# A change to a kernel

A Trainium2 kernel in raw Bass. Each change is traced through the code before it is run; then its result is given, and at the end why.

## The inputs

The reference program's inputs, by name, type and shape:

~~~text
x: float32 [8, 256, 256]
ctx_1024: float32 [8, 256, 256]
L0_attn_Wqkv: float32 [768, 256]
L0_attn_bqkv: float32 [768]
L0_attn_Wo: float32 [256, 256]
L0_attn_bo: float32 [256]
L0_xattn_Wq: float32 [256, 256]
L0_xattn_bq: float32 [256]
L0_xattn_Wk: float32 [256, 256]
L0_xattn_bk: float32 [256]
L0_xattn_Wv: float32 [256, 256]
L0_xattn_bv: float32 [256]
L0_xattn_gamma: float32 [256]
L0_xattn_beta: float32 [256]
L0_ffn_w_router: float32 [256, 8]
L0_ffn_wi: float32 [8, 256, 1024]
L0_ffn_wo: float32 [8, 1024, 256]
~~~

## The kernel

This version passes the check below. Parts that the changes do not touch are left out, as marked.

~~~python
from contextlib import ExitStack
import concourse.bass as bass
from concourse import mybir
F32 = mybir.dt.float32
BF16 = mybir.dt.bfloat16
U32 = mybir.dt.uint32
ALU = mybir.AluOpType
ACT = mybir.ActivationFunctionType
AX = mybir.AxisListType.X
P = 128
B, T, D = 8, 256, 256
H, HD, WIN = 16, 16, 64
C = D // P
STEP_B = 2
ST = STEP_B * T
STEPS = B // STEP_B
TT = ST // P
QT = T // P
NT = B * QT
G = H // 4
# ... lines 21 to 25 left out
E, TOPK, CAP, F = 8, 2, 160, 1024
GROUPS = 2
GT = NT // GROUPS
SLOTS = GROUPS * CAP
FC = F // P
FULL = SLOTS // P
REST = SLOTS - FULL * P
# ... lines 33 to 64 stand in the diff
    return WORK_JOBS[seg[0] + seg[1] if seg[0] == "Y1" else seg[0]]
XB = 6
# ... lines 67 to 74 left out
class WorkTurns:
    def __init__(self):
        self.local = {}
        self.total = {}
# ... lines 79 to 85 stand in the diff
                    self.local[(name, seg, j)] = (b, count[b])
                    count[b] += 1
# ... lines 88 to 90 left out
        name, it = phase
# ... lines 92 to 97 left out
def wait(eng, sem, value):
    if not isinstance(value, int) or value > 0:
        eng.wait_ge(sem, value)
def attention_and_experts(nc: bass.Bass, a, out):
    turns = WorkTurns()
    with ExitStack() as ctx:
        def sb(name, shape, dt=F32):
            return ctx.enter_context(nc.sbuf_tensor(name, shape, dt))
        def sem(name):
            return ctx.enter_context(nc.semaphore(name))
# ... lines 108 to 110 left out
        pv = ctx.enter_context(nc.psum_tensor("pv", [P, 512], F32))
# ... lines 112 to 118 left out
        wqkvT = sb("wqkvT", [P, C, 3 * D])
        woT = sb("woT", [P, C, D])
        wc = {n: sb(f"w{n}_c", [P, C, D]) for n in "qkv"}
        bias_rows = sb("bias_rows", [4 * C, P])
        bias = sb("bias", [P, 2, 2 * C])
# ... lines 124 to 128 left out
        xres = sb("xres", [P, NT, D])
        xin = sb("xin", [P, TT, D])
        ctxin = sb("ctxin", [P, TT, D])
        xb = sb("xb", [P, TT, D])
        xT = sb("xT", [P, C, ST])
        fq = {"s": sb("fq_s", [P, C, ST]), "c": sb("fq_c", [P, C, ST])}
# ... lines 135 to 141 stand in the diff
        for i, key in enumerate(("sq", "sk", "cq", "ck")):
            stack[key] = arena[:, i * ARENA_U:(i + 1) * ARENA_U].bitcast(BF16).rearrange("p (h t) -> p h t", h=H)
# ... lines 144 to 152 left out
        ynT = sb("ynT", [P, C, T])
# ... lines 154 to 157 left out
        lnv = sb("lnv", [P, QT])
        newton = sb("newton", [P, QT])
# ... lines 160 to 166 stand in the diff
        onesb = sb("onesb", [P, P], BF16)
# ... lines 168 to 182 stand in the diff
        put = sb("put", [P, GROUPS * TOPK * GT], U32)
# ... lines 184 to 191 left out
        assert at <= 4 * ARENA_U
# ... lines 193 to 199 stand in the diff
        y_dram = nc.dram_tensor("expert_y", [E * SLOTS + 1, D], F32).ap()
        cleared = sem("cleared"); zeros_ready = sem("zeros_ready"); routed = sem("routed")
        diff_ready = sem("diff_ready"); expd_ready = sem("expd_ready"); choice_ready = sem("choice_ready")
        counted = sem("counted"); put_done = sem("put_done"); got_sem = [sem(f"got{i}") for i in range(NT // QT)]
# ... lines 204 to 208 left out
        out_ready = sem("out_ready"); out_stored = [sem(f"out_stored{i}") for i in range(2)]
        w_in = sem("w_in"); w_in2 = sem("w_in2"); x_in = sem("x_in"); ctx_in = sem("ctx_in")
# ... lines 211 to 213 left out
        nat_full = [sem(f"nat_full{i}") for i in range(2)]
        nat_free = [sem(f"nat_free{i}") for i in range(2)]
        byk_full = [sem(f"byk_full{i}") for i in range(2)]
        pv_full = sem("pv_full")
# ... lines 218 to 224 stand in the diff
        m_stored = sem("m_stored"); m_rows = sem("m_rows")
        exp_ready = sem("exp_ready")
        x1_ready = sem("x1_ready"); x2_ready = sem("x2_ready")
        x2_free = sem("x2_free")
        var_ready = sem("var_ready"); rstd_ready = sem("rstd_ready"); lnv_ready = sem("lnv_ready")
        dve_seq = sem("dve_seq"); pool_seq = sem("pool_seq")
# ... lines 231 to 253 stand in the diff
                eng.wait_ge(work_free[b], n + 1)
# ... lines 255 to 265 left out
        def _(sp):
# ... lines 267 to 276 left out
            for dst, src in ((bv["s"], a["L0_attn_bqkv"][2 * D:3 * D]), (bv["c"], a["L0_xattn_bv"]), (bo, a["L0_attn_bo"]),
                             (gamma, a["L0_xattn_gamma"]), (beta, a["L0_xattn_beta"])):
                sp.dma_start(dst[:, :], src.partition_broadcast(P)).then_inc(w_in, 16)
            for i in range(1, STEPS):
                sp.dma_start(xres[:, i * TT:(i + 1) * TT, :], x_v[:, i * TT:(i + 1) * TT, :]).then_inc(x_in, 16)
            for n in "qkv":
# ... lines 283 to 325 stand in the diff
                wait(sp, m_rows, were_loaded)
# ... lines 327 to 334 stand in the diff
                sp.dma_start(wi[i], wi_v[:, bass.ds(e, 1), :, :].rearrange("p e c f -> p (e c) f")).then_inc(wi_in[i], 16)
                sp.dma_start(wo[i], wo_v[:, bass.ds(e, 1), :, :].rearrange("p e c f -> p (e c) f")).then_inc(wo_in[i], 16)
# ... lines 337 to 366 left out
        def _(pe):
            def work_job(phase, seg, j, emit):
                b, n = turns.at(phase, seg, j)
                wait(pe, work_free[b], n)
                emit(work[b]).then_inc(work_full[b], 1)
            def transposes(bank, srcs):
                for i, src in enumerate(srcs):
                    last = nc.tensor.transpose(bank[:, i * P:(i + 1) * P], src, ident[:, :])
                return last
            def by_feature(bank, w, m):
                for c in range(C):
                    last = nc.tensor.matmul(bank[:, :], w[:, c, m * P:(m + 1) * P], xT[:, c, :], start=(c == 0), stop=(c == C - 1))
                return last
            def by_token(bank, w, t0):
                for t in range(2):
                    for c in range(C):
                        last = nc.tensor.matmul(bank[:, t * D:(t + 1) * D], xT[:, c, (t0 + t) * P:(t0 + t + 1) * P], w[:, c, :],
                                                start=(c == 0), stop=(c == C - 1))
                return last
            def chunks_in(phase, seg, src):
                for c in range(C):
                    work_job(phase, seg, c, lambda bank: transposes(bank, [src[:, t, c * P:(c + 1) * P] for t in range(TT)]))
            pe.wait_ge(consts, 1)
            pe.wait_ge(w_in, 16 * W_LOADS)
            for m in range(8):
# ... lines 392 to 412 stand in the diff
                    pe.wait_ge(w_in2, 16 * 4)
                chunks_in(ph, seg, ctxin)
                emptied(pe, ph, seg, 0, 1)
                for m in range(C):
                    work_job(ph, seg, C + m, lambda bank: by_feature(bank, wc["k"], m))
# ... lines 418 to 429 stand in the diff
                w = mask.shape[2]
                for i, (lhsT, rhs) in enumerate(pairs):
                    last = nc.tensor.matmul(bank[:, i * w:(i + 1) * w], lhsT, rhs, start=False, stop=(i == len(pairs) - 1))
# ... lines 433 to 440 stand in the diff
                k1 = t0 + T - mq1[layer].shape[2]
                banks = [(mq0[layer], range(4 * g, 4 * g + 4), t0, t0)]
                banks += [(mq1[layer], range(4 * g + 2 * n, 4 * g + 2 * n + 2), t0 + P, k1) for n in range(2)]
                for i, (mask, heads, q0, k0) in enumerate(banks):
                    job = 3 * g + i
# ... lines 446 to 448 left out
            def M(ph, seg, step, layer, b):
                pe.wait_ge(mp_ready, unit(step, layer, b) + 1)
                def rows(bank):
                    o = bank[:, :].bitcast(BF16)
                    for t in range(QT):
                        last = nc.tensor.transpose(o[:, t * P:(t + 1) * P], mp[:, t, :], identb[:, :])
# ... lines 455 to 466 stand in the diff
                        cols, src = ((0, KEYS0[layer]), (0, KEYS0[layer])) if kt == 0 else ((P, T), (256, 384))
                        last = nc.tensor.matmul(pv[32 * j:32 * j + 32, cols[0]:cols[1]], vone[layer][:, b * QT + kt, h, :],
                                                probs[:, g % 2, j, src[0]:src[1]], start=(kt == 0), stop=(kt == QT - 1),
                                                skip_group_check=True)
                last.then_inc(pv_full, 1)
            def T_(ph, seg, step, layer, b, g):
                q, k = stack[layer + "q"], stack[layer + "k"]
# ... lines 474 to 487 stand in the diff
                    product_v(ph, step, U, layer, b, g - 1)
                if g == G - 1:
# ... lines 490 to 496 stand in the diff
                    work_job(ph, seg, QT, lambda bank: transposes(
                        bank, [fq["c"][:, c, b * T + t * P:b * T + (t + 1) * P] for t in range(QT) for c in range(C)]))
            def Y2(ph, seg, step, layer, b):
# ... lines 500 to 504 left out
                def project(bank):
                    for t in range(QT):
                        for c in range(C):
                            last = nc.tensor.matmul(bank[:, t * D:(t + 1) * D], ynT[:, c, t * P:(t + 1) * P], woT[:, c, :],
                                                    start=(c == 0), stop=(c == C - 1))
                    return last
                work_job(ph, seg, 0, project)
            def R(ph, seg, step, layer, b):
# ... lines 513 to 516 left out
                def router(bank):
                    for t in range(QT):
                        for c in range(C):
                            last = nc.tensor.matmul(bank[:, t * 8:(t + 1) * 8], x2T[:, c, t * P:(t + 1) * P], wr[:, c, :],
                                                    start=(c == 0), stop=(c == C - 1))
# ... lines 522 to 536 stand in the diff
                wait(pe, ex_free[b], n)
                emit(banks8[b]).then_inc(ex_full[b], 1)
# ... lines 539 to 541 left out
                    def emit(bank):
                        for t in range(FULL + 1):
                            n = P if t < FULL else REST
                            mm = nc.tensor.transpose(bank[:, t * P:t * P + n], xe[i][0:n, t, c * P:(c + 1) * P], ident[0:n, 0:n])
                        return mm
# ... lines 547 to 550 left out
                    def emit(bank):
                        for c in range(C):
                            mm = nc.tensor.matmul(bank[:, 0:SLOTS], wi[i][:, c, f * P:(f + 1) * P], xeT[i][:, c, :],
                                                  start=(c == 0), stop=(c == C - 1))
                        return mm
# ... lines 556 to 561 left out
                    def emit(bank):
                        for f in range(FC):
                            mm = nc.tensor.matmul(bank[:, 0:D], hT[i][:, f, t * P:(t + 1) * P], wo[i][:, f, :],
                                                  start=(f == 0), stop=(f == FC - 1))
                        return mm
# ... lines 567 to 586 left out
        def _(act):
            nc.scalar.preload_act_table_set("natural_log_exp_and_others")
            def take(phase, seg, j, emit):
                b, n = turns.at(phase, seg, j)
                act.wait_ge(work_full[b], n + 1)
                return emit(work[b]).then_inc(work_free[b], 1)
            def copy_out(phase, seg, j, dst, cols=512):
                take(phase, seg, j, lambda bank: nc.scalar.activation(dst, bank[:, 0:cols] if dst.ndim == 2 else
                     bank[:, 0:cols].rearrange("p (a b) -> p a b", a=dst.shape[1]), ACT.Copy))
            def xT_out(ph, seg):
                for c in range(C):
                    copy_out(ph, seg, c, xT[:, c, :])
            def f_out(phase, seg, j, dst, part, func, bias, scale):
                def emit(bank):
                    nc.scalar.activation(dst, bank[:, :], func, bias=bias, scale=scale)
                    return nc.scalar.activation(part, bank[:, :], func, bias=bias, scale=scale)
                take(phase, seg, j, emit)
# ... lines 604 to 643 stand in the diff
                    if i < 2:
# ... lines 645 to 652 left out
            def rstd_of(number):
                act.wait_ge(var_ready, number + 1)
# ... lines 655 to 671 stand in the diff
                b, n = expert_turn(job, it)
                act.wait_ge(ex_full[b], n + 1)
                emit(banks8[b]).then_inc(ex_free[b], 1)
# ... lines 675 to 692 left out
        def _(dve):
# ... lines 694 to 702 left out
            def split23(dst, f, rest, last_sem, before):
                wait(dve, last_sem, before)
                link(V.tensor_tensor(rest, f, dst[0], ALU.subtract))
                link(V.tensor_copy(dst[1], rest))
                V.tensor_tensor(dst[2], rest, dst[1], ALU.subtract).then_inc(last_sem, 1)
            bk, n = turns.at(("pro", 0), ("W",), 8)
            dve.wait_ge(work_full[bk], n + 1)
            by_col = work[bk][:, 0:4 * C].rearrange("p (l m) -> p l m", l=2)
# ... lines 711 to 723 stand in the diff
                    v = vone[layer][:, 2 * n:2 * n + 2, :, 0:HD]
# ... lines 725 to 728 left out
                    else:
# ... lines 730 to 742 stand in the diff
                    job = 3 * g + i
                    bank = nat[job % 2]
                    dve.wait_ge(nat_full[job % 2], U * 6 + job // 2 + 1)
# ... lines 746 to 751 left out
                    V.tensor_reduce(dst, src, AX, ALU.max, negate=True).then_inc(nat_free[job % 2], 1)
                if g == G - 1:
                    for n in range(2):
                        dve.wait_ge(nat_free[n], (U + 1) * 6)
# ... lines 756 to 768 stand in the diff
                link(V.tensor_scalar(newton[:, :], newton[:, :], -0.5, 1.5, ALU.mult, ALU.add))
# ... lines 770 to 773 left out
            def Y1(ph, seg, step, layer, b):
# ... lines 775 to 785 left out
                dve.wait_ge(work_full[bk], n + 1)
# ... lines 787 to 798 stand in the diff
                dve.wait_ge(xb_ready, step + 1)
# ... lines 800 to 812 stand in the diff
            link(i)
            V.tensor_tensor(diff[:, :, :], top[:, :, :], top[:, :, 0:1].broadcast_to([P, NT, 8]), ALU.subtract).then_inc(diff_ready, 1)
# ... lines 815 to 861 left out
            for n in range(NT // QT):
                dve.wait_ge(got_sem[n], QT * TOPK * 16)
                wait(dve, out_ready, n)
                for k in range(TOPK):
                    for t in range(QT):
                        tile = n * QT + t
                        i = V.scalar_tensor_tensor(out=r[:, t, :], in0=got[:, tile * TOPK + k, :], scalar=gates[:, tile, k:k + 1],
# ... lines 869 to 875 stand in the diff
            seq = [0]
            def link(ins):
# ... lines 878 to 919 left out
            g_.memset(goes_on[:, :].rearrange("p (a b) -> p a b", b=TOPK * GT)[:, :, 0:1], 0.0).then_inc(zeros_ready, 1)
            pool.wait_ge(zeros_ready, 1)
# ... lines 922 to 960 stand in the diff
            for tile in range(NT):
# ... lines 962 to 991 left out
~~~

## The check

Each version is built for the chip and then run in the instruction-level simulator with its race detector on. The run must end, and the outputs must be finite and agree with the reference within bounds. A version can fail by a data race, a semaphore race, a deadlock, NaN or inf, wrong values, a read of memory that it has not written, or a refusal by the build. The simulator fills memory that was never written with NaN and refuses most reads of bytes that still belong to an earlier tile. The race detector takes semaphore waits and drains, with what follows from them, as order. Queue order serves between TensorE's matmuls and transposes, except in the row-tile case below; on another engine it does not order a compute instruction's write after an earlier compute instruction's read, whatever the distance. It also counts as data races, when nothing orders them, two engines on one PSUM bank and 32-partition quadrant, reads included; two matmuls from different row tiles of one tiling mode into one bank and quadrant; and two Pool instructions in which different Q7 cores both read or both write the same 16 partitions, the cores being counted from each operand's start partition. A wait on an engine's compute instruction covers its earlier compute instructions. Most reads of SBUF or PSUM bytes last written under another tensor's name are refused, padding included.

## Change 1, to the kernel above

~~~diff
--- before.py
+++ after.py
@@ -33,32 +33,23 @@
 BAD = 4096.0
 NEG = -3.0e38
 EPS = 1e-5
-PROLOGUE = (
-    [("SF",)] + [("N", "s", 0, g) for g in range(G)] + [("CK",), ("M", "s", 0)]
-    + [("N", "s", 1, 0), ("N", "s", 1, 1), ("T", "s", 0, 0), ("N", "s", 1, 2), ("T", "s", 0, 1), ("N", "s", 1, 3)]
-    + [("T", "s", 0, 2), ("M", "s", 1), ("T", "s", 0, 3), ("Y1", "s", 0), ("T", "s", 1, 0), ("Y2", "s", 0)]
-    + [("T", "s", 1, 1), ("Y3", "s", 0), ("T", "s", 1, 2), ("T", "s", 1, 3), ("Y1", "s", 1), ("CV",), ("Y2", "s", 1)]
-    + [("Y3", "s", 1), ("CQ",)]
+BODY = (
+    [("N", "s", 1, 0), ("N", "s", 1, 1), ("T", "s", 0, 0), ("N", "s", 1, 2), ("T", "s", 0, 1), ("N", "s", 1, 3)]
+    + [("T", "s", 0, 2), ("M", "s", 1), ("T", "s", 0, 3), ("T", "s", 1, 0), ("Y1", "s", 0), ("T", "s", 1, 1)]
+    + [("Y2", "s", 0), ("T", "s", 1, 2), ("Y3", "s", 0), ("L3", "s", 0), ("T", "s", 1, 3), ("CQ", "c", 0), ("Y1", "s", 1)]
+    + [("SX",), ("Y2", "s", 1), ("SQ",), ("Y3", "s", 1), ("SK",), ("L3", "s", 1), ("SV",), ("CQ", "c", 1), ("XB",)]
+    + [("N", "c", 0, g) for g in range(G)] + [("N", "c", 1, 0), ("M", "c", 0), ("N", "c", 1, 1), ("N", "c", 1, 2)]
+    + [("T", "c", 0, 0), ("N", "c", 1, 3), ("T", "c", 0, 1), ("N", "s", 0, 0), ("M", "c", 1), ("T", "c", 0, 2)]
+    + [("N", "s", 0, 1), ("T", "c", 0, 3), ("T", "c", 1, 0), ("Y1", "c", 0), ("N", "s", 0, 2), ("T", "c", 1, 1)]
+    + [("L1", "c", 0), ("N", "s", 0, 3), ("T", "c", 1, 2), ("L2", "c", 0), ("M", "s", 0), ("T", "c", 1, 3)]
+    + [("CK",), ("Y1", "c", 1), ("R", "c", 0), ("L1", "c", 1), ("CV",), ("L2", "c", 1), ("R", "c", 1)]
 )
-LOOP = (
-    [("SF",)] + [("N", "c", 0, g) for g in range(G)] + [("N", "c", 1, 0), ("M", "c", 0)]
-    + [("N", "c", 1, g) for g in range(1, G)] + [("T", "c", 0, 0), ("M", "c", 1), ("T", "c", 0, 1)]
-    + [("T", "c", 0, 2), ("T", "c", 0, 3), ("Y1", "c", 0)]
-    + [("N", "s", 0, 0), ("N", "s", 0, 1), ("T", "c", 1, 0), ("N", "s", 0, 2), ("T", "c", 1, 1), ("N", "s", 0, 3)]
-    + [("R", "c", 0), ("T", "c", 1, 2), ("M", "s", 0), ("T", "c", 1, 3), ("Y1", "c", 1)]
-    + [("N", "s", 1, 0), ("N", "s", 1, 1), ("T", "s", 0, 0), ("N", "s", 1, 2), ("T", "s", 0, 1), ("N", "s", 1, 3)]
-    + [("R", "c", 1), ("T", "s", 0, 2), ("M", "s", 1), ("T", "s", 0, 3), ("Y1", "s", 0), ("T", "s", 1, 0), ("Y2", "s", 0)]
-    + [("T", "s", 1, 1), ("Y3", "s", 0), ("T", "s", 1, 2), ("T", "s", 1, 3), ("Y1", "s", 1), ("CK",), ("Y2", "s", 1)]
-    + [("CV",), ("Y3", "s", 1), ("CQ",)]
-)
-EPILOGUE = (
-    [("N", "c", 0, g) for g in range(G)] + [("N", "c", 1, 0), ("M", "c", 0)]
-    + [("N", "c", 1, g) for g in range(1, G)] + [("T", "c", 0, 0), ("M", "c", 1), ("T", "c", 0, 1)]
-    + [("T", "c", 0, 2), ("T", "c", 0, 3), ("Y1", "c", 0)]
-    + [("T", "c", 1, 0), ("T", "c", 1, 1), ("R", "c", 0), ("T", "c", 1, 2), ("T", "c", 1, 3), ("Y1", "c", 1)]
-    + [("R", "c", 1)]
-)
-WORK_JOBS = {"SF": 8, "CK": 4, "CV": 2, "CQ": 4, "M": 1, "Y1s": 2, "Y1c": 3, "Y2": 1, "Y3": 1, "R": 2, "W": 9}
+def for_next(seg):
+    return seg[0] in ("SX", "SQ", "SK", "SV", "XB", "CK", "CV") or seg[0:3] in (("N", "s", 0), ("M", "s", 0))
+PROLOGUE = [("SX",), ("SQ",), ("SK",), ("SV",), ("XB",), ("CK",), ("CV",)] + [("N", "s", 0, g) for g in range(G)] + [("M", "s", 0)]
+LOOP = BODY
+EPILOGUE = [seg for seg in BODY if not for_next(seg)]
+WORK_JOBS = {"SX": 2, "SQ": 2, "SK": 2, "SV": 2, "CK": 4, "CV": 2, "CQ": 2, "M": 1, "Y1s": 2, "Y1c": 3, "Y2": 1, "Y3": 1, "R": 2, "W": 9}
 WB = 2
 W_LOADS = 10
 def jobs_of(seg):
@@ -79,7 +70,7 @@
         for name, plan in (("pro", [("W",)] + PROLOGUE), ("loop", LOOP), ("epi", EPILOGUE)):
             n, count = 0, [0] * WB
             for seg in plan:
-                if seg[0] in ("N", "T"):
+                if seg[0] in ("N", "T", "XB", "L1", "L2", "L3"):
                     continue
                 for j in range(jobs_of(seg)):
                     b = n % WB
@@ -135,7 +126,8 @@
         fk = sb("fk", [P, C, ST])
         resq = sb("resq", [P, ST])
         resk = sb("resk", [P, ST])
-        parts = {"q": sb("parts_q", [P, C, 3, ST], BF16), "k": sb("parts_k", [P, C, 3, ST], BF16)}
+        parts = {k: sb(f"parts_{k}", [P, C, 3, ST], BF16) for k in ("sq", "cq", "k")}
+        parts["sk"] = parts["ck"] = parts["k"]
         arena = sb("arena", [P, 4 * H * ST // 2])
         ARENA_U = H * ST // 2
         stack = {}
@@ -160,7 +152,7 @@
         eps = sb("eps", [P, 1])
         x1 = sb("x1", [P, TT, D])
         x2 = sb("x2", [P, QT, D])
-        x2T = sb("x2T", [P, C, T])
+        x2T = ynT
         logits = sb("logits", [P, NT, E])
         iota_e = sb("iota_e", [P, E])
         tri = sb("tri", [P, P], BF16)
@@ -168,15 +160,13 @@
         NM = GROUPS * E * TOPK * GT
         goes_on = sb("goes_on", [P, NM])
         gbase = sb("gbase", [P, GROUPS, TOPK * GT])
-        top = sb("top", [P, NT, 8])
-        topi = sb("topi", [P, NT, 8], U32)
-        diff = sb("diff", [P, NT, 8])
-        expd = sb("expd", [P, NT, 8])
+        top, topi, diff, expd = (fk[:, 0, i * NT * 8:(i + 1) * NT * 8].rearrange("p (t e) -> p t e", e=8) for i in range(4))
+        topi = topi.bitcast(U32)
         esum = sb("esum", [P, NT])
         gates = sb("gates", [P, NT, TOPK])
         idxf = sb("idxf", [P, NT, TOPK])
         choice = sb("choice", [P, NM], BF16)
-        before = sb("before", [P, NM])
+        before = fk[:, 1, 0:NM]
         pos = sb("pos", [P, GROUPS, TOPK * GT])
         slot = sb("slot", [P, GROUPS, TOPK * GT])
         late = sb("late", [P, GROUPS, TOPK * GT])
@@ -193,7 +183,7 @@
         YE = FULL * D + P
         ye = [xb[:, :, :].rearrange("p a b -> p (a b)")[:, 0:YE], ctxin[:, :, :].rearrange("p a b -> p (a b)")[:, 0:YE]]
         got = arena[:, 0:NT * TOPK * D].rearrange("p (n d) -> p n d", d=D)
-        zeros = sb("zeros", [P, D])
+        zeros = sb("zeros", [P, D // 2])
         part_dram = {k: nc.dram_tensor(f"part_{k}", [D, 3, ST], BF16).ap() for k in ("sq", "sk", "cq", "ck")}
         m_dram = nc.dram_tensor("m_rows", [MR, H, T], BF16).ap()
         x_dram = nc.dram_tensor("expert_x", [E * SLOTS, D], F32).ap()
@@ -218,7 +208,8 @@
         yT_ready = sem("yT_ready")
         xin_ready = sem("xin_ready"); xb_ready = sem("xb_ready")
         split = {"q": sem("split_q"), "k": sem("split_k")}
-        stored = {"q": sem("stored_q"), "k": sem("stored_k")}
+        stored = {k: sem(f"stored_{k}") for k in ("sq", "cq", "k")}
+        stored["sk"] = stored["ck"] = stored["k"]
         stacked = {k: sem(f"stacked_{k}") for k in ("sq", "sk", "cq", "ck")}
         v_ready = sem("v_ready")
         mp_ready = sem("mp_ready")
@@ -231,23 +222,29 @@
         done = sem("done")
         def unit(step, layer, b):
             return step * 4 + (b if layer == "s" else 2 + b)
+        EXP0, PV0, YT0 = 2, 2, 1
+        def q_splits(step, layer, b=0):
+            if layer == "s":
+                return 0 if isinstance(step, int) else (step * 3 - 1) * C
+            return (step * 3 + 1 + (b if isinstance(step, int) else 2 * b)) * C
+        def k_splits(step, layer):
+            return (step * 2 + (0 if layer == "s" else 1)) * C
         def norms_before(step, layer, b):
             return step * 6 + (b if layer == "s" else 2 + 2 * b)
         def walk(handlers, fori):
-            def run(plan, phase, s_step, c_step):
+            def run(plan, phase, step, following):
                 for seg in plan:
                     f = handlers.get(seg[0])
                     if f is not None:
-                        step = c_step if len(seg) > 1 and seg[1] == "c" else s_step
-                        f(phase, seg, step, *seg[1:])
-            run(PROLOGUE, ("pro", 0), 0, 0)
+                        f(phase, seg, following if for_next(seg) else step, *seg[1:])
+            run(PROLOGUE, ("pro", 0), None, 0)
             with fori(0, STEPS - 1) as it:
                 if "begin" in handlers:
                     handlers["begin"]()
-                run(LOOP, ("loop", it), it + 1, it)
+                run(LOOP, ("loop", it), it, it + 1)
             if "begin" in handlers:
                 handlers["begin"]()
-            run(EPILOGUE, ("epi", 0), STEPS, STEPS - 1)
+            run(EPILOGUE, ("epi", 0), STEPS - 1, None)
         def emptied(eng, phase, seg, *jobs):
             for j in jobs:
                 b, n = turns.at(phase, seg, j)
@@ -283,43 +280,48 @@
                 sp.dma_start(wc[n][:, :, :], a[f"L0_xattn_W{n}"].rearrange("(c p) n -> p c n", p=P)).then_inc(w_in2, 16)
             sp.dma_start(wr[:, :, :], a["L0_ffn_w_router"].rearrange("(c p) e -> p c e", p=P)).then_inc(w_in2, 16)
             sp.wait_ge(zeros_ready, 1)
-            sp.dma_start(x_dram.rearrange("(n p) d -> p n d", p=P),
-                         zeros[:, :].unsqueeze(1).broadcast_to([P, E * SLOTS // P, D])).then_inc(cleared, 16)
-            sp.dma_start(y_dram[E * SLOTS:E * SLOTS + 1, :], zeros[0:1, :]).then_inc(cleared, 16)
+            sp.dma_start(x_dram.rearrange("(p n) (a d) -> p (n a) d", p=P, a=2),
+                         zeros[:, :].unsqueeze(1).broadcast_to([P, E * SLOTS // P * 2, D // 2])).then_inc(cleared, 16)
+            sp.dma_start(y_dram[E * SLOTS:E * SLOTS + 1, :].rearrange("o (a d) -> o a d", a=2),
+                         zeros[0:1, :].unsqueeze(1).broadcast_to([1, 2, D // 2])).then_inc(cleared, 16)
             ctx_v = a["ctx_1024"].rearrange("b (t p) d -> p (b t) d", p=P)
             part_v = {k: v.rearrange("(h r) s t -> r s h t", r=HD) for k, v in part_dram.items()}
             def held(*values):
                 for v in values:
-                    if not isinstance(v, int):
+                    if v is not None and not isinstance(v, int):
                         sp.compute_val(v)
                 return values
-            def stack_side(layer, side, step, waits):
+            def stack_side(layer, side, step, n_split, n_loads, tokens, free):
                 key = layer + side
-                n_before = step * 2 + (0 if layer == "s" else 1)
-                was_loaded, is_split, is_stored = held(step * (6 * 16), (n_before + 1) * C, (n_before + 1) * 16)
-                waits = [(s, held(v)[0]) for s, v in waits]
-                sp.wait_ge(split[side], is_split)
-                wait(sp, stacked[key], was_loaded)
-                sp.dma_start(part_dram[key].rearrange("(c p) s t -> p c s t", p=P), parts[side][:, :, :, :])\
-                    .then_inc(stored[side], 16)
-                for s, v in waits:
-                    wait(sp, s, v)
-                sp.wait_ge(stored[side], is_stored)
+                *is_split, is_stored, is_free = held(*(n_split + c + 1 for c in range(C)), (n_loads + 1) * (C * 16), free)
+                t0, t1 = tokens
+                if is_free is not None:
+                    sp.wait_ge(pv_full, is_free)
+                for c in range(C):
+                    sp.wait_ge(split[side], is_split[c])
+                    sp.dma_start(part_dram[key][c * P:(c + 1) * P, :, t0:t1], parts[key][:, c, :, t0:t1]).then_inc(stored[key], 16)
+                sp.wait_ge(stored[key], is_stored)
                 slots = Q_SLOTS if side == "q" else K_SLOTS
                 for i, part in enumerate(slots):
-                    sp.dma_start(stack[key][i * HD:(i + 1) * HD, :, :], part_v[key][:, part, :, :])\
+                    sp.dma_start(stack[key][i * HD:(i + 1) * HD, :, t0:t1], part_v[key][:, part, :, t0:t1])\
                         .then_inc(stacked[key], 16)
-            def unit_used(layer, step):
-                return [(pv_full, (unit(step, layer, 1) - 4 + 1) * G)]
-            def SF(ph, seg, step):
+            def last_use(layer, step):
+                if isinstance(step, int) and step == 0:
+                    return None
+                return PV0 + (unit(step, layer, 1) - 4 + 1) * G
+            def SX(ph, seg, step):
                 sp.dma_start(ctxin[:, :, :], ctx_v[:, bass.ds(step * TT, TT), :]).then_inc(ctx_in, 16)
-                stack_side("s", "q", step, unit_used("s", step))
+            def SQ(ph, seg, step):
+                stack_side("s", "q", step, q_splits(step, "s"), step, (0, ST), last_use("s", step))
+            def SK(ph, seg, step):
                 if isinstance(step, int):
                     emptied(sp, ph, ("W",), 6, 7)
-                stack_side("s", "k", step, [])
-            def CQ(ph, seg, step):
-                stack_side("c", "k", step, unit_used("c", step))
-                stack_side("c", "q", step, [])
+                stack_side("s", "k", step, k_splits(step, "s"), step * 2, (0, ST), last_use("s", step))
+            def CK(ph, seg, step):
+                stack_side("c", "k", step, k_splits(step, "c"), step * 2 + 1, (0, ST), last_use("c", step))
+            def CQ(ph, seg, step, layer, b):
+                stack_side("c", "q", step, q_splits(step, "c", b), step * STEP_B + b, (b * T, (b + 1) * T),
+                           PV0 + (unit(step, "s", 0) + 1) * G)
             def M(ph, seg, step, layer, b):
                 were_loaded, are_stored = held(unit(step, layer, b) * 16, unit(step, layer, b) * 16 + 16)
                 emptied(sp, ph, seg, 0)
@@ -327,8 +329,8 @@
                 sp.dma_start(m_dram.rearrange("m h t -> (m h) t"), mT[:, :]).then_inc(m_stored, 16)
                 sp.wait_ge(m_stored, are_stored)
                 sp.dma_start(stack[layer + "q"][KR:KR + MR, :, b * T:(b + 1) * T], m_dram).then_inc(m_rows, 16)
-            walk({"SF": SF, "CQ": CQ, "M": M}, sp.Fori)
-            sp.wait_ge(pv_full, 2 * B * G)
+            walk({"SX": SX, "SQ": SQ, "SK": SK, "CK": CK, "CQ": CQ, "M": M}, sp.Fori)
+            sp.wait_ge(pv_full, PV0 + 2 * B * G)
             wi_v = a["L0_ffn_wi"].rearrange("e (c p) f -> p e c f", p=P)
             wo_v = a["L0_ffn_wo"].rearrange("e (c p) d -> p e c d", p=P)
             def load_weights(e, i):
@@ -392,21 +394,24 @@
                 work_job(("pro", 0), ("W",), m,
                          lambda bank: transposes(bank, [arena[:, m * D + c * P:m * D + (c + 1) * P] for c in range(C)]))
             work_job(("pro", 0), ("W",), 8, lambda bank: nc.tensor.transpose(bank[:, 0:4 * C], bias_rows[:, :], ident[0:4 * C, 0:4 * C]))
-            def SF(ph, seg, step):
+            def SX(ph, seg, step):
                 if isinstance(step, int):
                     pe.wait_ge(x_in, 16)
                 else:
                     pe.wait_ge(xin_ready, step)
                 chunks_in(ph, seg, xin)
+            def SQ(ph, seg, step):
                 if isinstance(step, int):
                     emptied(pe, ph, ("W",), 6, 7)
-                emptied(pe, ph, seg, 0, 1)
+                emptied(pe, ph, ("SX",), 0, 1)
                 for m in range(C):
-                    work_job(ph, seg, C + m, lambda bank: by_feature(bank, wqkvT, m))
+                    work_job(ph, seg, m, lambda bank: by_feature(bank, wqkvT, m))
+            def SK(ph, seg, step):
                 for m in range(C):
-                    work_job(ph, seg, 2 * C + m, lambda bank: by_feature(bank, wqkvT, C + m))
+                    work_job(ph, seg, m, lambda bank: by_feature(bank, wqkvT, C + m))
+            def SV(ph, seg, step):
                 for n in range(2):
-                    work_job(ph, seg, 3 * C + n, lambda bank: by_token(bank, wqkvT[:, :, 2 * D:3 * D], 2 * n))
+                    work_job(ph, seg, n, lambda bank: by_token(bank, wqkvT[:, :, 2 * D:3 * D], 2 * n))
             def CK(ph, seg, step):
                 pe.wait_ge(ctx_in, (step + 1) * 16)
                 if isinstance(step, int):
@@ -418,12 +423,18 @@
             def CV(ph, seg, step):
                 for n in range(2):
                     work_job(ph, seg, n, lambda bank: by_token(bank, wc["v"], 2 * n))
-            def CQ(ph, seg, step):
-                pe.wait_ge(x1_ready, (step + 1) * STEP_B)
-                chunks_in(ph, seg, x1)
-                emptied(pe, ph, seg, 0, 1)
-                for m in range(C):
-                    work_job(ph, seg, C + m, lambda bank: by_feature(bank, wc["q"], m))
+            def CQ(ph, seg, step, layer, b):
+                pe.wait_ge(x1_ready, step * STEP_B + b + 1)
+                work_job(ph, seg, 0, lambda bank: transposes(
+                    bank, [x1[:, b * QT + t, c * P:(c + 1) * P] for c in range(C) for t in range(QT)]))
+                emptied(pe, ph, seg, 0)
+                def project(bank):
+                    for m in range(C):
+                        for c in range(C):
+                            last = nc.tensor.matmul(bank[:, m * T:(m + 1) * T], wc["q"][:, c, m * P:(m + 1) * P], xT[:, c, b * T:(b + 1) * T],
+                                                    start=(c == 0), stop=(c == C - 1))
+                    return last
+                work_job(ph, seg, 1, project)
             def bank_scores(bank, full, mask, pairs):
                 n = mask.shape[1] * mask.shape[2]
                 nc.tensor.matmul(bank[:, 0:n], identb[:, :], mask[:, :, :].rearrange("p a b -> p (a b)"), start=True, stop=False)
@@ -433,8 +444,11 @@
                 last.then_inc(full, 1)
             def N(ph, seg, step, layer, b, g):
                 q, k = stack[layer + "q"], stack[layer + "k"]
+                if g == 0 and layer == "c":
+                    pe.wait_ge(stacked["cq"], (step * STEP_B + b + 1) * (6 * 16))
                 if b == 0 and g == 0:
-                    pe.wait_ge(stacked[layer + "q"], (step + 1) * (6 * 16))
+                    if layer == "s":
+                        pe.wait_ge(stacked["sq"], (step + 1) * (6 * 16))
                     pe.wait_ge(stacked[layer + "k"], (step + 1) * (6 * 16))
                 U = unit(step, layer, b)
                 t0 = b * T
@@ -455,12 +469,10 @@
                     return last
                 work_job(ph, seg, 0, rows)
             def product_v(ph, step, U, layer, b, g):
-                pe.wait_ge(exp_ready, U * (3 * G) + 3 * g + 3)
-                if g == 0 and layer == "s":
-                    emptied(pe, ph, ("SF",), 3 * C, 3 * C + 1)
-                elif g == 0:
+                pe.wait_ge(exp_ready, EXP0 + U * (3 * G) + 3 * g + 3)
+                if g == 0 and layer == "c":
                     pe.wait_ge(v_ready, (step + 1) * 2)
-                wait(pe, yT_ready, U * G + g)
+                pe.wait_ge(yT_ready, YT0 - 1 + U * G + g + 1)
                 for kt in range(QT):
                     for j in range(4):
                         h = 4 * g + j
@@ -474,14 +486,13 @@
                 U = unit(step, layer, b)
                 if g == 0:
                     pe.wait_ge(m_rows, U * 16 + 16)
-                    if ph[0] == "pro" and b == 0:
-                        pe.wait_ge(ones_ready, 1)
+                    pe.wait_ge(ones_ready, 1)
                 t0, n0 = b * T, KEYS0[layer]
                 banks = [(mk0[layer], range(4 * g + 2 * n, 4 * g + 2 * n + 2), t0, t0, n0) for n in range(2)]
                 banks.append((mk1[layer], range(4 * g, 4 * g + 4), t0 + P, t0 + P, P))
                 for i, (mask, heads, k0, q0, w) in enumerate(banks):
                     job = 3 * g + i
-                    wait(pe, exp_ready, U * (3 * G) + job - 1)
+                    pe.wait_ge(exp_ready, EXP0 + U * (3 * G) + job - 1)
                     bank_scores(byk[job % 2], byk_full[job % 2], mask,
                                 [(k[0:KR + MR, h, k0:k0 + P], q[0:KR + MR, h, q0:q0 + w]) for h in heads])
                 if g > 0:
@@ -490,7 +501,7 @@
                     product_v(ph, step, U, layer, b, g)
             def Y1(ph, seg, step, layer, b):
                 U = unit(step, layer, b)
-                pe.wait_ge(yT_ready, (U + 1) * G)
+                pe.wait_ge(yT_ready, YT0 + (U + 1) * G)
                 for t in range(QT):
                     work_job(ph, seg, t, lambda bank: transposes(bank, [yT[:, g, t * P:(t + 1) * P] for g in range(G)]))
                 if layer == "c":
@@ -522,15 +533,17 @@
                     return last
                 work_job(ph, seg, 1, router)
             pe.wait_ge(consts, 2)
-            walk({"SF": SF, "CK": CK, "CV": CV, "CQ": CQ, "N": N, "M": M, "T": T_, "Y1": Y1, "Y2": Y2, "Y3": Y3, "R": R}, pe.Fori)
+            pe.sem_inc(pv_full, PV0)
+            walk({"SX": SX, "SQ": SQ, "SK": SK, "SV": SV, "CK": CK, "CV": CV, "CQ": CQ, "N": N, "M": M, "T": T_, "Y1": Y1, "Y2": Y2,
+                  "Y3": Y3, "R": R}, pe.Fori)
             pe.wait_ge(choice_ready, 1)
             pe.wait_ge(consts, 2)
             nc.tensor.matmul(spare[:, 0:NM], tri[:, :], choice[:, :], start=True, stop=True)
             nc.tensor.matmul(spare[:, NM:2 * NM], onesb[:, :], choice[:, :], start=False, stop=True, skip_group_check=True)\
                 .then_inc(counted, 1)
             emptied(pe, ("epi", 0), ("R", "c", 1), 0, 1)
-            pe.wait_ge(exp_ready, 2 * B * 3 * G)
-            pe.wait_ge(yT_ready, 2 * B * G)
+            pe.wait_ge(exp_ready, EXP0 + 2 * B * 3 * G)
+            pe.wait_ge(yT_ready, YT0 + 2 * B * G)
             pe.wait_ge(routed, 1)
             def ex_job(job, it, emit):
                 b, n = expert_turn(job, it)
@@ -604,40 +617,44 @@
             for m in range(8):
                 dst = wqkvT[:, :, m * P:(m + 1) * P] if m < 6 else woT[:, :, (m - 6) * P:(m - 5) * P]
                 copy_out(("pro", 0), ("W",), m, dst, cols=2 * P)
-            def q_step(step, layer):
-                return step * 2 + (0 if layer == "s" else 1)
-            def SF(ph, seg, step):
+            def SX(ph, seg, step):
                 xT_out(ph, seg)
+            def SQ(ph, seg, step):
                 if isinstance(step, int):
                     emptied(act, ph, ("W",), 8)
                     act.wait_ge(consts, 2)
-                wait(act, stored["q"], q_step(step, "s") * 16)
                 for m in range(C):
-                    f_out(ph, seg, C + m, fq["s"][:, m, :], parts["q"][:, m, 0, :], ACT.Identity, bias[:, 0, m:m + 1], 0.25)
-                wait(act, stored["k"], q_step(step, "s") * 16)
+                    f_out(ph, seg, m, fq["s"][:, m, :], parts["sq"][:, m, 0, :], ACT.Identity, bias[:, 0, m:m + 1], 0.25)
+            def SK(ph, seg, step):
+                wait(act, stored["k"], step * 2 * (C * 16))
                 for m in range(C):
-                    f_out(ph, seg, 2 * C + m, fk[:, m, :], parts["k"][:, m, 0, :], ACT.Identity, bias[:, 0, C + m:C + m + 1], 1.0)
+                    f_out(ph, seg, m, fk[:, m, :], parts["sk"][:, m, 0, :], ACT.Identity, bias[:, 0, C + m:C + m + 1], 1.0)
             def CK(ph, seg, step):
                 xT_out(ph, seg)
-                act.wait_ge(stored["k"], q_step(step, "c") * 16)
+                act.wait_ge(stored["k"], (step * 2 + 1) * (C * 16))
                 for m in range(C):
-                    f_out(ph, seg, C + m, fk[:, m, :], parts["k"][:, m, 0, :], ACT.Relu, bias[:, 1, C + m:C + m + 1], 1.0)
-            def CQ(ph, seg, step):
-                xT_out(ph, seg)
-                act.wait_ge(stored["q"], q_step(step, "c") * 16)
-                for m in range(C):
-                    f_out(ph, seg, C + m, fq["c"][:, m, :], parts["q"][:, m, 0, :], ACT.Relu, bias[:, 1, m:m + 1], 0.25)
+                    f_out(ph, seg, C + m, fk[:, m, :], parts["ck"][:, m, 0, :], ACT.Relu, bias[:, 1, C + m:C + m + 1], 1.0)
+            def CQ(ph, seg, step, layer, b):
+                copy_out(ph, seg, 0, xT[:, :, b * T:(b + 1) * T])
+                def emit(bank):
+                    t = slice(b * T, (b + 1) * T)
+                    for m in range(C):
+                        act_in = bank[:, m * T:(m + 1) * T]
+                        nc.scalar.activation(fq["c"][:, m, t], act_in, ACT.Relu, bias=bias[:, 1, m:m + 1], scale=0.25)
+                        last = nc.scalar.activation(parts["cq"][:, m, 0, t], act_in, ACT.Relu, bias=bias[:, 1, m:m + 1], scale=0.25)
+                    return last
+                take(ph, seg, 1, emit)
             def M(ph, seg, step, layer, b):
                 U = unit(step, layer, b)
                 wait(act, m_stored, U * 16)
                 take(ph, seg, 0, lambda bank: nc.scalar.activation(mT[:, :], bank[0:MR * H, :].bitcast(BF16)[:, 0:T], ACT.Copy))
             def yT_out(U, g):
-                act.wait_ge(pv_full, U * G + g + 1)
+                act.wait_ge(pv_full, PV0 + U * G + g + 1)
                 nc.scalar.activation(yT[:, g, :], pv[:, 0:T], ACT.Copy).then_inc(yT_ready, 1)
             def T_(ph, seg, step, layer, b, g):
                 U = unit(step, layer, b)
                 n0 = KEYS0[layer]
-                wait(act, pv_full, U * G + g - 1)
+                act.wait_ge(pv_full, PV0 + U * G + g - 1)
                 for i in range(3):
                     job = 3 * g + i
                     act.wait_ge(byk_full[job % 2], U * 6 + job // 2 + 1)
@@ -655,17 +672,19 @@
                 nc.scalar.activation(lnv[:, :], mv[:, :, 1], ACT.Ln, bias=eps[:, :]).then_inc(lnv_ready, 1)
                 act.wait_ge(lnv_ready, number + 1)
                 nc.scalar.activation(rstd[:, :], lnv[:, :], ACT.Exp, scale=-0.5).then_inc(rstd_ready, 1)
-            def Y1(ph, seg, step, layer, b):
-                if layer == "c":
-                    for i in range(2):
-                        rstd_of(norms_before(step, layer, b) + i)
-            def Y3(ph, seg, step, layer, b):
+            def L3(ph, seg, step, layer, b):
                 rstd_of(norms_before(step, layer, b))
+            def L1(ph, seg, step, layer, b):
+                rstd_of(norms_before(step, layer, b))
+            def L2(ph, seg, step, layer, b):
+                rstd_of(norms_before(step, layer, b) + 1)
             def Y2(ph, seg, step, layer, b):
                 copy_out(ph, seg, 0, ynT[:, :, :])
             def R(ph, seg, step, layer, b):
                 copy_out(ph, seg, 0, x2T[:, :, :])
-            walk({"SF": SF, "CK": CK, "CQ": CQ, "M": M, "T": T_, "Y1": Y1, "Y2": Y2, "Y3": Y3, "R": R}, act.Fori)
+            act.sem_inc(exp_ready, EXP0)
+            act.sem_inc(yT_ready, YT0)
+            walk({"SX": SX, "SQ": SQ, "SK": SK, "CK": CK, "CQ": CQ, "M": M, "T": T_, "L1": L1, "L2": L2, "L3": L3, "Y2": Y2, "R": R}, act.Fori)
             act.wait_ge(diff_ready, 1)
             nc.scalar.activation(expd[:, :, :], diff[:, :, :], ACT.Exp).then_inc(expd_ready, 1)
             def ex_take(job, it, emit):
@@ -711,13 +730,9 @@
             V.tensor_scalar(bias[:, :, 0:C], by_col[:, :, 0:C], 0.25, None, ALU.mult)
             V.tensor_copy(bias[:, :, C:2 * C], by_col[:, :, C:2 * C]).then_inc(work_free[bk], 1)
             dve.wait_ge(w_in, 16 * W_LOADS)
-            def q_split(ph, seg, layer, n_before):
-                for m in range(C):
-                    emptied(dve, ph, seg, C + m)
-                    split23([parts["q"][:, m, i, :] for i in range(3)], fq[layer][:, m, :], resq[:, :], split["q"],
-                            n_before * C + m)
             def v_out(ph, seg, j0, layer, step):
-                wait(dve, pv_full, (unit(step, layer, 1) - 4 + 1) * G)
+                if not isinstance(step, int):
+                    dve.wait_ge(pv_full, PV0 + (unit(step, layer, 1) - 4 + 1) * G)
                 for n in range(2):
                     b, cnt = turns.at(ph, seg, j0 + n)
                     dve.wait_ge(work_full[b], cnt + 1)
@@ -730,13 +745,21 @@
                         V.tensor_tensor(v, src, bvb, ALU.add).then_inc(work_free[b], 1)
                         emptied(dve, ph, seg, j0 + n)
                         V.tensor_scalar(v, v, 0.0, None, ALU.max).then_inc(v_ready, 1)
-            def SF(ph, seg, step):
-                q_split(ph, seg, "s", step * 2)
-                v_out(ph, seg, 3 * C, "s", step)
+            def SQ(ph, seg, step):
+                for m in range(C):
+                    emptied(dve, ph, seg, m)
+                    split23([parts["sq"][:, m, i, :] for i in range(3)], fq["s"][:, m, :], resq[:, :], split["q"],
+                            q_splits(step, "s") + m)
+            def SV(ph, seg, step):
+                v_out(ph, seg, 0, "s", step)
             def CV(ph, seg, step):
                 v_out(ph, seg, 0, "c", step)
-            def CQ(ph, seg, step):
-                q_split(ph, seg, "c", step * 2 + 1)
+            def CQ(ph, seg, step, layer, b):
+                emptied(dve, ph, seg, 1)
+                t = slice(b * T, (b + 1) * T)
+                for m in range(C):
+                    split23([parts["cq"][:, m, i, t] for i in range(3)], fq["c"][:, m, t], resq[:, 0:T], split["q"],
+                            q_splits(step, "c", b) + m)
             def N(ph, seg, step, layer, b, g):
                 U = unit(step, layer, b)
                 for i in range(3):
@@ -756,13 +779,14 @@
                     wait(dve, m_stored, U * 16)
                     link(V.tensor_copy(mp[:, :, 0:H], negm[:, :, :]))
                     split23([mp[:, :, i * H:(i + 1) * H] for i in range(3)], negm[:, :, :], rm[:, :, :], mp_ready, U)
-            def norm(number, dst_of, last):
+            def moments():
                 for t in range(QT):
                     i = V.bn_stats(stats[:, t, :], r[:, t, :])
                 link(i)
                 for t in range(QT):
                     i = V.bn_aggr(mv[:, t, :], stats[:, t, :])
                 i.then_inc(var_ready, 1)
+            def scaled(number, dst_of, last):
                 dve.wait_ge(rstd_ready, number + 1)
                 link(V.tensor_tensor(newton[:, :], rstd[:, :], rstd[:, :], ALU.mult))
                 link(V.scalar_tensor_tensor(out=newton[:, :], in0=mv[:, :, 1], scalar=EPS, in1=newton[:, :], op0=ALU.add, op1=ALU.mult))
@@ -787,12 +811,16 @@
                 V.scalar_tensor_tensor(out=r[:, :, :], in0=work[bk][:, :].rearrange("p (t d) -> p t d", t=QT), scalar=4.0,
                                        in1=ynat[:, :, :], op0=ALU.mult, op1=ALU.add).then_inc(work_free[bk], 1)
                 emptied(dve, ph, seg, QT)
-                norm(norms_before(step, layer, b), lambda t: r[:, t, :], link)
+                moments()
+            def L1(ph, seg, step, layer, b):
+                scaled(norms_before(step, layer, b), lambda t: r[:, t, :], link)
                 link(V.tensor_tensor(r[:, :, :], r[:, :, :], gamma[:, :].unsqueeze(1).broadcast_to([P, QT, D]), ALU.mult))
                 link(V.tensor_tensor(r[:, :, :], r[:, :, :], beta[:, :].unsqueeze(1).broadcast_to([P, QT, D]), ALU.add))
                 link(V.tensor_tensor(r[:, :, :], r[:, :, :], x1[:, b * QT:(b + 1) * QT, :], ALU.add))
+                moments()
+            def L2(ph, seg, step, layer, b):
                 dve.wait_ge(x2_free, step * STEP_B + b + 1)
-                norm(norms_before(step, layer, b) + 1, lambda t: x2[:, t, :], lambda i: i.then_inc(x2_ready, 1))
+                scaled(norms_before(step, layer, b) + 1, lambda t: x2[:, t, :], lambda i: i.then_inc(x2_ready, 1))
             def Y3(ph, seg, step, layer, b):
                 bk, n = turns.at(ph, seg, 0)
                 dve.wait_ge(work_full[bk], n + 1)
@@ -800,13 +828,16 @@
                 V.tensor_tensor(r[:, :, :], work[bk][:, :].rearrange("p (t d) -> p t d", t=QT), xb[:, b * QT:(b + 1) * QT, :],
                                 ALU.add).then_inc(work_free[bk], 1)
                 emptied(dve, ph, seg, 0)
-                norm(norms_before(step, layer, b), lambda t: x1[:, b * QT + t, :], lambda i: i.then_inc(x1_ready, 1))
+                moments()
+            def L3(ph, seg, step, layer, b):
+                scaled(norms_before(step, layer, b), lambda t: x1[:, b * QT + t, :], lambda i: i.then_inc(x1_ready, 1))
             def R(ph, seg, step, layer, b):
                 bk, n = turns.at(ph, seg, 1)
                 dve.wait_ge(work_full[bk], n + 1)
                 V.tensor_copy(logits[:, bass.ds((step * STEP_B + b) * QT, QT), :],
                               work[bk][:, 0:QT * 8].rearrange("p (t e) -> p t e", t=QT)).then_inc(work_free[bk], 1)
-            walk({"begin": begin, "SF": SF, "CV": CV, "CQ": CQ, "N": N, "Y1": Y1, "Y3": Y3, "R": R}, dve.Fori)
+            walk({"begin": begin, "SQ": SQ, "SV": SV, "CV": CV, "CQ": CQ, "N": N, "Y1": Y1, "L1": L1, "L2": L2, "Y3": Y3, "L3": L3,
+                  "R": R}, dve.Fori)
             emptied(dve, ("epi", 0), ("R", "c", 1), 1)
             for t in range(NT):
                 i = V.max(top[:, t, :], logits[:, t, :])
@@ -869,7 +900,8 @@
                                                    in1=xres[:, tile, :] if k == 0 else r[:, t, :], op0=ALU.mult, op1=ALU.add)
                     link(i)
                 wait(dve, out_stored[n % 2], n // 2 * 16)
-                norm(6 * STEPS + n, lambda t: xin[:, (n % 2) * QT + t, :], lambda i: i.then_inc(out_ready, 1))
+                moments()
+                scaled(6 * STEPS + n, lambda t: xin[:, (n % 2) * QT + t, :], lambda i: i.then_inc(out_ready, 1))
         @block.gpsimd
         def _(pool):
             g_ = nc.gpsimd
@@ -922,39 +954,41 @@
             g_.affine_select(out=tri[:, :], in_=tri[:, :], compare_op=ALU.is_ge, fill=0.0, base=0,
                              pattern=[[1, P]], channel_multiplier=-1).then_inc(consts, 1)
             pool.wait_ge(consts, 2)
-            def k_split(ph, seg, j0, n_before):
+            def k_split(ph, seg, key, j0, n_before):
                 for m in range(C):
                     emptied(pool, ph, seg, j0 + m)
-                    p = [parts["k"][:, m, i, :] for i in range(3)]
-                    wait(pool, split["k"], n_before * C + m)
+                    p = [parts[key][:, m, i, :] for i in range(3)]
+                    wait(pool, split["k"], n_before + m)
                     link(g_.tensor_tensor(resk[:, :], fk[:, m, :], p[0], ALU.subtract))
                     link(g_.tensor_copy(p[1], resk[:, :]))
                     g_.tensor_tensor(p[2], resk[:, :], p[1], ALU.subtract).then_inc(split["k"], 1)
-            def SF(ph, seg, step):
+            def SX(ph, seg, step):
+                if not isinstance(step, int):
+                    g_.tensor_copy(xin[:, :, :], xres[:, bass.ds(step * TT, TT), :]).then_inc(xin_ready, 1)
+            def XB(ph, seg, step):
                 if isinstance(step, int):
                     pool.wait_ge(x_in, 16 * STEPS)
+                    pool.wait_ge(w_in, 16 * W_LOADS)
                 else:
-                    g_.tensor_copy(xin[:, :, :], xres[:, bass.ds(step * TT, TT), :]).then_inc(xin_ready, 1)
                     pool.wait_ge(xin_ready, step)
                     pool.wait_ge(x1_ready, step * STEP_B)
-                if isinstance(step, int):
-                    pool.wait_ge(w_in, 16 * W_LOADS)
                 g_.tensor_tensor(xb[:, :, :], xin[:, :, :], bo[:, :].unsqueeze(1).broadcast_to([P, TT, D]), ALU.add)\
                     .then_inc(xb_ready, 1)
-                k_split(ph, seg, 2 * C, step * 2)
+            def SK(ph, seg, step):
+                k_split(ph, seg, "sk", 0, k_splits(step, "s"))
                 if isinstance(step, int):
                     emptied(pool, ph, ("W",), 6, 7)
                     pool.wait_ge(split["k"], C)
                     link(g_.memset(stack["sk"][KR:KR + MR, :, :], 1.0))
                     g_.memset(stack["ck"][KR:KR + MR, :, :], 1.0).then_inc(ones_ready, 1)
                     pool.wait_ge(ones_ready, 1)
-            def CQ(ph, seg, step):
-                k_split(ph, ("CK",), C, step * 2 + 1)
+            def CK(ph, seg, step):
+                k_split(ph, seg, "ck", C, k_splits(step, "c"))
             def R(ph, seg, step, layer, b):
                 n = step * STEP_B + b
                 pool.wait_ge(x2_ready, n + 1)
                 g_.tensor_copy(xres[:, bass.ds(n * QT, QT), :], x2[:, :, :]).then_inc(x2_free, 1)
-            walk({"begin": begin, "SF": SF, "CQ": CQ, "R": R}, pool.Fori)
+            walk({"begin": begin, "SX": SX, "XB": XB, "SK": SK, "CK": CK, "R": R}, pool.Fori)
             pool.wait_ge(routed, 1)
             pool.wait_ge(cleared, 32)
             pool.wait_ge(x2_free, B + 1)
~~~

### Trace

1. The hunks, in order.
- Plans: `BODY` serves loop and epilogue, `for_next` marks next-step segments, `CQ` splits per batch, `SF` splits into `SX/SQ/SK/SV`, and `L1/L2/L3` and `XB` appear.
- `WorkTurns`: skips the segments that use no work bank.
- SBUF: `parts` becomes three buffers. `x2T` aliases `ynT`. `top/topi/diff/expd/before` alias `fk`. `zeros` is halved.
- Semaphores: `stored` is per buffer. `EXP0/PV0/YT0` bias `exp_ready`, `pv_full` and `yT_ready`. `q_splits/k_splits` are new.
- SP: the zero DMAs are reshaped. `stack_side` loses `wait(sp, stacked[key], was_loaded)`, and takes token ranges and one `pv_full` wait.
- PE, ACT, DVE and Pool handlers are re-divided to match. `norm` splits into `moments` and `scaled`.

2. Space. The third `parts` buffer adds 2*3*512*2 = 6144 B per partition. `x2T` returns 2048, the four routing tiles 4*512 = 2048, `before` 1024 and `zeros` 512. Net growth is 512 B, so no sum is needed.

3. Aliases in `fk`. NT*8 = 128 columns, so four views fill `fk[:, 0, 0:512]`. NM = 2*8*2*8 = 256 fits in `fk[:, 1]`. Is Pool's last read of `fk` (the step 3 `CK` split) before DVE's `V.max`? SP waits `split["k"]` before loading `stack["ck"]`, PE waits `stacked["ck"]` in `N`, and DVE waits on the later PE router job. Ordered, and the tensor name is the same.

4. Alias `x2T = ynT`, both [128, 2, 256]. ACT's `R` copy waits for `work_full` of the `R` transposes, which come after every `Y3` matmul on PE. The next `Y2` copy likewise waits for a PE job behind the router matmuls. The wait covers PE's earlier reads, so it closes.

5. Split counts. DVE order is SQ(0) in the prologue, then CQ0, SQ(next), CQ1 per trip. With C = 2, trip 0 starts at 2: CQ0 uses (0*3+1)*2 = 2, SQ(1) uses (3-1)*2 = 4, CQ1 uses (0+1+2)*2 = 6. Trip 1 starts at 8 = (3+1)*2. The epilogue starts at 20: CQ0 gives (9+1)*2 = 20 and CQ1 gives (10+1)*2 = 22. `k_splits` runs 0, 2, 4, ... in the order SK, CK. All agree.

6. Biased semaphores. For U = 0, job 0, PE waits `exp_ready` for 2+0-1 = 1, which `act.sem_inc(exp_ready, EXP0)` meets. For U = 0, g = 0, `yT_ready` needs 1, which YT0 supplies. ACT needs `pv_full` at 2+0-1 = 1, met by `pe.sem_inc(pv_full, PV0)`. At the end 2+64, 2+192 and 1+64 match the products, exponentials and copies. No hang here.

7. `yT` with `("T", "s", 1, 0)` now before `("Y1", "s", 0)`. Can ACT overwrite `yT[:, 0]` too soon? The product for g = 0 of the new unit is issued inside T(1), after Y1 on PE, and ACT waits for its `pv_full`. Closed.

8. `parts["sq"]` loses ACT's wait on `stored`. PE's `N s 0 0` waited `stacked["sq"]`, whose loads SP issues only after `sp.wait_ge(stored[key], is_stored)`. ACT's next SQ waits a later PE job, so the earlier DMA reads are finished. `parts["cq"]` halves close the same way through `N c b`.

9. V for self attention: `product_v` lost its `emptied` wait. DVE runs SV before `N s 0` and `M s 0`, and PE's `pe.wait_ge(mp_ready, unit(step, layer, b) + 1)` covers the earlier DVE write to `vone`. Closed.

10. `xT` halves. CQ0 overwrites columns 0:256 after CV, SX overwrites all after CQ0's project, and CQ1 writes 256:512 after SV. Each ACT write waits for a PE job queued behind those reads. The two matmul groups of `project` use disjoint columns, and the first finishes before the second starts, so clearing the bank's bits (the Trainium skill, PSUM) loses nothing.

11. Zero DMA: `(p n) (a d) -> p (n a) d` gives [128, 40, 128] and the source is broadcast to 2560//128*2 = 40. The shapes match.

12. Norm numbers per step: L3 0 and 1, then L1/L2 c0 2 and 3, and c1 4 and 5, in DVE and ACT order alike. `x2` is overwritten by L2 c1 after DVE's `R c 0` and `x2_free`. Whether Y1 c1 writes `r` safely after L2 c0's last read depends partly on omitted Y1 lines; nothing printed shows a fault.

13. The two CQ loads and `stacked["cq"]`. Each call ends with six DMAs `.then_inc(stacked[key], 16)`, 96 in all. For step 0, CQ0 brings the total to 96 and CQ1 to 192. PE waits `pe.wait_ge(stacked["cq"], (step * STEP_B + b + 1) * (6 * 16))`, which is 96 at `N c 0 0` and 192 at `N c 1 0`. In `BODY`, `N c 0 0` comes after `("CQ", "c", 1), ("XB",)`. Can CQ1's DMAs be in flight when PE waits for 96?

14. What does SP wait for before CQ1's six loads? The list is `pv_full` at PV0 + (unit(step,"s",0)+1)*G, `split["q"]`, and `stored["cq"]` at (2*step+2)*32. Between the two calls come SX, SQ and SK, with waits on `pv_full`, splits, and the `sq` and `k` stores. None is on `stacked["cq"]`.

PE cannot supply the order either. Its first wait for CQ0's loads is at `N c 0 0`, behind its own CQ1 work, and CQ1's split follows from that work. The deleted `wait(sp, stacked[key], was_loaded)` was the place where earlier loads were awaited. For `sq`, `sk` and `ck` the `pv_full` wait replaces it, because PE passed `N` before those products. For CQ1 against CQ0 it does not.

15. Consequence. The count of 96 can be made of part of CQ0's increments and part of CQ1's. The Trainium skill, DMA: Bandwidth & Descriptors, says that DMAs in flight sharing one semaphore can let a wait pass before the earlier one has landed, and that completion is not FIFO per issuing engine. The matmuls of `N c 0 0` could then read unlanded rows of `stack["cq"]`. The same holds in every trip and in the epilogue (value 672 at step 3). The printed `x_in` wait for 16, with three later loads on the same semaphore, looks alike; the lines before it are left out and may hold a wait, so it settles nothing.

16. Remaining places. Loads for the halves touch disjoint columns in `part_dram` and `stack["cq"]`, so no DRAM conflict arises. `XB` waits `x1_ready` and `xin_ready`. Segment order gives no cycle: DVE's L3, L1 and L2 each wait on an ACT segment whose `var_ready` increment DVE has already issued.

17. Weighing. The counts, aliases and buffer reuses close. The one open fault is the partial wait on `stacked["cq"]` with CQ1's increments unordered against it. Typical timing probably lands CQ0 first, so wrong values are less likely than a report by the race detector. The forecast is a semaphore race, with some doubt over how the detector treats DMAs of one queue.

Verdict before the run: it fails with a semaphore race (chance of passing: 30 in 100).

### Result

The version passed the check.

## Why change 1 passed

A near version deadlocked:

~~~text
DeadlockException: Deadlock detected!
simulate(): machine quiescent with 12 timeline(s) still parked — deadlock:
  Core 0: PL waits for an instruction of its own.
  The program has branches, so an instruction said to be still to come may never run.
  Core 0: PL is stuck at I-5294 (TensorTensor, kernel.py:962): split_k (Sem164) is 2 and must be >= 4. PL I-5298 (TensorTensor, kernel.py:964) would add 1, but comes 2 instructions after this wait, on the same engine; 5 more instructions would add to it.
[cut]
~~~

From that version to this one:

~~~diff
--- before.py
+++ after.py
@@ -959,5 +959,5 @@
                     emptied(pool, ph, seg, j0 + m)
                     p = [parts[key][:, m, i, :] for i in range(3)]
-                    wait(pool, split["k"], n_before * C + m)
+                    wait(pool, split["k"], n_before + m)
                     link(g_.tensor_tensor(resk[:, :], fk[:, m, :], p[0], ALU.subtract))
                     link(g_.tensor_copy(p[1], resk[:, :]))
~~~

The near version broke on the unit of the split counts. `k_splits` returns `(step * 2 + (0 if layer == "s" else 1)) * C`, so C is already in it. Pool must therefore wait with `wait(pool, split["k"], n_before + m)`.

With C = 2, SK of step 0 waits 0 (skipped) and 1, then CK waits 2 and 3. Each `m` adds one, so every wait names exactly the splits already issued.

The near version kept the old `n_before * C + m`. SK at step 0 still gave 0 and 1, so it ran. CK at step 0 gave 2 * 2 + 0 = 4 while only two splits existed. That is the message: `split_k` "is 2 and must be >= 4", on Pool's first TensorTensor of the split. The next increment, I-5298, comes two instructions later on the same engine, so nothing could release it.

The deciding rule comes from the code and the message: an in-order engine cannot wait for an increment that only it makes further on.

The wait blamed in the trace, `stacked["cq"]` for 96, was accepted. Likely the checker orders CQ0's loads before CQ1's through SP's waits on `stored`, whose stores SP issues after CQ0's loads; no printed line says so.

On a chip. No chip run of this version is shown, and a pass in the simulator leaves that open.

The trace in hindsight. Steps 14 and 15 went wrong; the counts of step 13 hold. They applied the DMA page's warning about shared semaphores to `pe.wait_ge(stacked["cq"], (step * STEP_B + b + 1) * (6 * 16))`. The check's text does not say how DMAs of one queue are ordered, and step 17 named that doubt yet still ranked the fault first.

The passing version has this pattern: no printed wait on `stacked["cq"]` stands between the two CQ calls on SP. But step 14 listed SP's wait on `stored["cq"]` and missed what it orders. Those stores span 128 partitions, so by the DMA page they run on all 16 engines, and each engine's increment lands only after every earlier write from that engine. CQ0's loads, issued earlier on the same queue, have therefore landed before SP issues CQ1's loads, and the count of 96 cannot be mixed.

Step 5 recounts correctly, but checked only what `k_splits` returns. It never quoted Pool's `n_before + m`, the line where the multiplication by C had to go. Step 2 was too quick as well: a growth of 512 B still needs room, and only the build showed that there was room.

To carry over. When a helper starts returning a count already multiplied, check every wait that consumes it for a second factor, on the first call whose count is not zero. Before calling the count of a shared DMA semaphore a race, look for waits between the two DMAs on other DMAs of the same queue that use all 16 engines.
